# LSTM over 256 steps with a condition-generated low-rank adapter

A Trainium2 kernel in raw Bass, and a series of changes to it. Each change is traced through the code, then its result is given.

The kernel runs 32 blocks of 8 LSTM steps. In each step TensorE adds the recurrent products to PSUM banks that ScalarE has seeded from `seed`, VectorE transposes the sums with `turn` and `turn_o`, ScalarE applies tanh, and VectorE forms the cell and hidden states. The `gates` buffers alternate by step parity, while the seed and hidden-state buffers alternate by block parity. GpSimd adds the input to each block's hidden states, and TensorE, VectorE and ScalarE push the sum through the adapter whose weights are made from the condition during the first blocks. Semaphores that count steps or blocks order the engines, and the SP queue moves inputs, seeds and outputs.

## The inputs

The reference program's inputs, by name, type and shape:

~~~text
x: float32 [16, 256, 256]
cond_1024: float32 [16, 256]
L0_cond_Wx: float32 [256, 1024]
L0_cond_Wh: float32 [256, 1024]
L0_cond_b: float32 [1024]
L1_cond_base_up: float32 [256, 256]
L1_cond_base_down: float32 [256, 256]
L1_cond_ln_gamma: float32 [256]
L1_cond_ln_beta: float32 [256]
L1_cond_W1: float32 [256, 256]
L1_cond_bias1: float32 [256]
L1_cond_W2: float32 [256, 8192]
L1_cond_bias2: float32 [8192]
~~~

## The kernel

This version passes the check below. Parts that the changes do not touch are left out, as marked.

~~~python
from contextlib import ExitStack
import concourse.bass as bass
from concourse import mybir
F32 = mybir.dt.float32
ALU = mybir.AluOpType
ACT = mybir.ActivationFunctionType
AX = mybir.AxisListType
B, T, D, H = 16, 256, 256, 256
G = 4
P = 128
NQ, NM, C = 4, 2, 32
TB = 8
NBLK = T // TB
RANK = 8
GC = 3 * C
OC = NM * C
ZW = NM * GC + OC
OG = NM
XQ = NQ
XW = G * H // XQ
LN_EPS = 1e-5
QUARTERS = (2, 1, 3, 0)
W_FIRST = 7
W_COLS = D * RANK // NQ
W_HALF = W_COLS // 2
EARLY = 2
W_PLACED = 16 * NQ
N_PIECES = 8
PIECES = ((0, 0, 0, 2, 2, 4, 5, 7, 8), (0, 1, 2, 3, 4, 5, 6, 7, 8), (0, 1, 2, 3, 4, 5, 6, 7, 8))
EVACUATE_AT = (1, 3, 5, 7)
N_X = 4
WARM_UP = 4
def lstm_adapter(nc, x, cond, Wx, Wh, b, base_up, base_down, gamma, beta, W1, bias1, W2, bias2, out):
    ctx = ExitStack()
    with ctx:
        def sb(name, shape):
            return ctx.enter_context(nc.sbuf_tensor(name, shape, F32))
        def psum(name):
            return ctx.enter_context(nc.psum_tensor(name, [P, 512], F32))
        def sem(name):
            return ctx.enter_context(nc.semaphore(name))
        ident = sb("ident", [P, P])
        zeros = sb("zeros", [P, P])
        ones = sb("ones", [P, P])
        gelu_0 = sb("gelu_0", [1, 1])
        own_row = sb("own_row", [P, B])
        neg_half = sb("neg_half", [B, 1])
        b_row = sb("b_row", [1, G * H])
        wx = sb("wx", [P, NM, G * H])
        wh = sb("wh", [P, NM, G * H])
        b_all = sb("b_all", [P, G * H])
        down = sb("down", [P, NM, D])
        up_raw = sb("up_raw", [P, NM, D])
        up_t = sb("up_t", [P, 2, D])
        a1_t = sb("a1_t", [P, D])
        b2_t = sb("b2_t", [P, D])
        b1_w = sb("b1_w", [P, 2, P])
        a2_w = sb("a2_w", [P, NM, P])
        c_in = sb("c_in", [B, D])
        c_gamma = sb("c_gamma", [B, D])
        c_beta = sb("c_beta", [B, D])
        c_mid = sb("c_mid", [B, D])
        c_sq = sb("c_sq", [B, D])
        c_norm = sb("c_norm", [B, D])
        c_stat = sb("c_stat", [B, 5])
        c_t = sb("c_t", [P, 2, B])
        w1 = sb("w1", [P, 2, D])
        b1_col = sb("b1_col", [P, 2])
        hid = sb("hid", [P, 2, B])
        w2_tiles = [sb(f"w2_{n}", [P, 2, D * RANK]) for n in range(3)]
        w2 = {q: w2_tiles[n % 3] for n, q in enumerate(QUARTERS)}
        w_bias = sb("w_bias", [P, 4, W_COLS])
        w_nat = [sb(f"w_nat{i}", [P, RANK, W_COLS // RANK]) for i in range(2)]
        w_tmp = sb("w_tmp", [P, 2, D])
        x_nat = [sb(f"x_nat{i}", [P, D]) for i in range(2)]
        x_t = [sb(f"x_t{i}", [P, NM, P]) for i in range(N_X)]
        proj = [sb(f"proj{i}", [P, G * H]) for i in range(2)]
        seed = [sb(f"seed{i}", [P, TB, ZW]) for i in range(2)]
        h_first = sb("h_first", [P, NM, B])
        gates_both = [sb(f"gates{i}", [P, NM, 4 * B]) for i in range(2)]
        gates = [[g[:, m, :] for m in range(NM)] for g in gates_both]
        gate_o = sb("gate_o", [P, NM * B])
        prod_both = sb("prod", [P, NM, 2 * B])
        prod = [prod_both[:, m, :] for m in range(NM)]
        h_t = [sb(f"h_t{i}", [P, NM, TB, 32]) for i in range(2)]
        xp = [sb(f"xp{i}", [P, NM, P]) for i in range(2)]
        xp_early = [sb(f"xp_early{i}", [P, NM, P]) for i in range(EARLY)]
        lanes = range(2)
        u_own = [sb(f"u_own{i}", [P, P]) for i in lanes]
        v_own = [sb(f"v_own{i}", [P, P]) for i in lanes]
        act_t = [sb(f"act_t{i}", [P, 2, P]) for i in lanes]
        y_t = sb("y_t", [P, NM, P])
        y_nat = [[sb(f"y_nat{lane}_{i}", [P, D]) for i in range(2)] for lane in lanes]
        z_bank = [psum(f"z{m}") for m in range(NM)]
        o_bank = psum("z_o")
        aux = psum("aux")
        out_bank = psum("out_bank")
        x_bank = [psum(f"x_bank{i}") for i in range(2)]
        tanc_bank = psum("tanc")
        tanc = [tanc_bank[:, 0:B], o_bank[:, 2 * OC:2 * OC + B]]
        cell = [tanc_bank[:, B:2 * B], z_bank[1][:, 2 * GC:2 * GC + B]]
        zt = [z_bank[m][:, GC:2 * GC] for m in range(NM)]
        zt_o = o_bank[:, OC:2 * OC]
        mid_bank, up_bank = (aux, x_bank[0]), (out_bank, x_bank[1])
        consts_made = sem("consts_made")
        zeroed = sem("zeroed")
        w_loaded = {n: sem(f"{n}_loaded") for n in
                    ("wx_if", "wx_og", "wh", "b", "down", "up", "ln", "cond", "w1")}
        w2_loaded = [sem(f"w2_loaded{q}") for q in range(4)]
        w_bias_zeroed, w_bias_loaded = sem("w_bias_zeroed"), sem("w_bias_loaded")
        w_placed = [sem(f"w_placed{q}") for q in range(4)]
        wx_ready, wh_ready = sem("wx_ready"), sem("wh_ready")
        b_psum = sem("b_psum")
        b_ready = sem("b_ready")
        bits_set = sem("bits_set")
        seeds_zeroed = sem("seeds_zeroed")
        h0_psum = sem("h0_psum")
        ln_step, ln_pow = sem("ln_step"), sem("ln_pow")
        cond_t_psum, cond_t_ready = sem("cond_t_psum"), sem("cond_t_ready")
        hidden_psum, hidden_ready = sem("hidden_psum"), sem("hidden_ready")
        up_psum, up_ready = sem("up_psum"), sem("up_ready")
        w_psum, w_biased = sem("w_psum"), sem("w_biased")
        wt_psum, wt_ready = sem("wt_psum"), sem("wt_ready")
        x_loaded = [sem(f"x_loaded{i}") for i in range(2)]
        xt_psum, xt_ready = sem("xt_psum"), sem("xt_ready")
        xz_psum, xz_ready = sem("xz_psum"), sem("xz_ready")
        seed_loaded = [sem(f"seed_loaded{i}") for i in range(2)]
        both = range(NM)
        seeded = [sem(f"seeded{m}") for m in both]
        seeded_o, zo_ready = sem("seeded_o"), sem("zo_ready")
        z_ready = [sem(f"z_ready{m}") for m in both]
        gates_ready = [sem(f"gates_ready{m}") for m in both]
        prod_ready = [sem(f"prod_ready{m}") for m in both]
        cell_ready = [sem(f"cell_ready{m}") for m in both]
        tanc_ready = [sem(f"tanc_ready{m}") for m in both]
        turned = [sem(f"turned{m}") for m in both]
        turned_o = sem("turned_o")
        ht_ready = [sem(f"ht_ready{m}") for m in both]
        xp_ready = sem("xp_ready")
        u_psum, u_ready = ([sem(f"{n}{i}") for i in lanes] for n in ("u_psum", "u_ready"))
        mid_psum, act_ready = ([sem(f"{n}{i}") for i in lanes] for n in ("mid_psum", "act_ready"))
        v_psum, v_ready = ([sem(f"{n}{i}") for i in lanes] for n in ("v_psum", "v_ready"))
        out_psum, y_ready = ([sem(f"{n}{i}") for i in lanes] for n in ("out_psum", "y_ready"))
        y_psum, y_copied = ([sem(f"{n}{i}") for i in lanes] for n in ("y_psum", "y_copied"))
        stored = [[sem(f"stored{lane}_{i}") for i in range(2)] for lane in lanes]
        block = ctx.enter_context(nc.Block())
        def gate_cols(t, gate):
            quadrants = t[:, :].rearrange("p (j n) -> p j n", n=ZW)
            if gate == 2:
                return quadrants[:, :, NM * GC:ZW].rearrange("p j (m c) -> p m j c", c=C)
            place = {0: 0, 1: 1, 3: 2}[gate]
            return quadrants[:, :, 0:NM * GC].rearrange("p j (m g c) -> p g m j c", m=NM, c=C)[:, place]
        class Blk:
            def __init__(self, it, par, shift=0):
                self.k = it * 2 + par + shift
                self.par, self.turn, self.p = self.k % 2, self.k // 2, par
            def plus(self, n):
                return Blk(0, 0, self.k + n)
            def at_least(self, n):
                return self.k >= n
            def exists(self):
                return 0 <= self.k < NBLK
        def schedule(one_block):
            for pair in range(NBLK // 2):
                for par in range(2):
                    one_block(Blk(pair, par), pair < NBLK // 2 - 1)
        class Job:
            def __init__(self, blk, lane):
                self.blk, self.lane = blk, lane
                self.seq = blk.plus(-EARLY) if lane == 0 else blk
                self.xp = xp[blk.par] if lane == 0 else xp_early[blk.k]
        def follower(k):
            return Job(k.plus(-1), 0) if k.at_least(EARLY + 1) else None
        def early(k):
            n = k.k - (NBLK - 2)
            return Job(Blk(0, 0, n), 1) if 0 <= n < EARLY else None
        def deferred(k):
            return k.plus(-1).k < NBLK - 2
# ... lines 179 to 181 left out
        def _(sp):
            def load_x(f):
                first = f.k * TB
                if f.at_least(2):
                    sp.wait_ge(xt_psum, f.k - 1)
                sp.dma_start(x_nat[f.par][:, :], x[:, first:first + TB, :]).then_inc(x_loaded[f.par], 16)
            def load_seed(f):
                consumed = f.k * TB - TB
                if f.at_least(2):
                    for gone in (*seeded, seeded_o):
                        sp.wait_ge(gone, consumed)
                else:
                    sp.wait_ge(seeds_zeroed, f.k + 1)
                sp.wait_ge(xz_ready, f.k * XQ + XQ)
                for j in range(NQ):
                    sp.dma_start(seed[f.par][32 * j:32 * j + B, :, :], proj[f.par][:, ZW * j:ZW * (j + 1)])\
                      .then_inc(seed_loaded[f.par], 16)
            def store_y(a):
                first = a.blk.k * TB
                sp.wait_ge(y_copied[a.lane], a.seq.k + 1)
                sp.dma_start(out[:, first:first + TB, :], y_nat[a.lane][a.seq.par][:, :])\
                  .then_inc(stored[a.lane][a.seq.par], 16)
            by_half = "(m p) n -> p m n"
            def load_cols(dst, src, lo, src_lo, n, name):
                sp.dma_start(dst[:, :, lo:lo + n], src.rearrange(by_half, m=NM)[:, :, src_lo:src_lo + n])\
                  .then_inc(w_loaded[name], 16)
            w2_q = W2.rearrange("(k p) (q n) -> q p k n", p=P, q=4)
            def load_w2(q):
                sp.dma_start(w2[q][:, :, :], w2_q[q]).then_inc(w2_loaded[q], 16)
# ... lines 211 to 254 left out
        def _(act):
            act.wait_ge(zeroed, 1)
            act.activation(gelu_0[:, :], zeros[0:1, 0:1], ACT.Gelu)
            def evacuate_x(f):
                act.wait_ge(xt_psum, f.k + 1)
                if f.at_least(N_X):
                    act.wait_ge(xp_ready, (f.k - N_X + 1) * 2)
                act.activation(x_t[f.k % N_X][:, :, :],
                               aux[:, 0:NM * P].rearrange("p (m t) -> p m t", m=NM), ACT.Copy,
                               scale=2.0).then_inc(xt_ready, 1)
            def seed_bank(buf, s, m):
                act.activation(z_bank[m][:, 0:GC], seed[buf][:, s, GC * m:GC * (m + 1)], ACT.Copy)\
                   .then_inc(seeded[m], 1)
            def seed_o(buf, s):
                act.activation(o_bank[:, 0:OC], seed[buf][:, s, NM * GC:ZW], ACT.Copy).then_inc(seeded_o, 1)
            def gelu_mid(a):
                act.wait_ge(mid_psum[a.lane], a.seq.k + 1)
                if a.seq.at_least(1):
                    act.wait_ge(out_psum[a.lane], a.seq.k)
                act.activation(act_t[a.lane][:, :, :],
                               mid_bank[a.lane][:, 0:2 * P].rearrange("p (l t) -> p l t", l=2),
                               ACT.Gelu, scale=0.5).then_inc(act_ready[a.lane], 1)
            def copy_y(a):
                act.wait_ge(y_psum[a.lane], a.seq.k + 1)
                if a.seq.at_least(2):
                    act.wait_ge(stored[a.lane][a.seq.par], a.seq.turn * 16)
                act.activation(y_nat[a.lane][a.seq.par][:, :], up_bank[a.lane][:, 0:D], ACT.Copy).then_inc(y_copied[a.lane], 1)
            def make_weights(k, s):
                if k == 0 and s == 3:
                    act.wait_ge(w_loaded["w1"], 32)
                    act.wait_ge(hidden_psum, 1)
                    for i in range(2):
                        act.activation(hid[:, i, :], aux[:, i * B:(i + 1) * B], ACT.Gelu,
                                       bias=b1_col[:, i:i + 1]).then_inc(hidden_ready, 1)
                if k == 0 and s in (4, 5):
                    act.wait_ge(up_psum, s - 3)
                    act.activation(up_t[:, s - 4, :], out_bank[:, 0:D], ACT.Copy).then_inc(up_ready, 1)
                if k == 2 and s in (0, 4):
                    n = s // 4
                    act.wait_ge(wt_psum, n + 1)
                    act.activation((a2_w, b1_w)[n][:, :, :], aux[:, 0:2 * P].rearrange("p (l t) -> p l t", l=2),
                                   ACT.Copy).then_inc(wt_ready, 1)
            def double_g(t, lo, ready):
                act.activation(t[:, :, lo:lo + H], t[:, :, lo:lo + H], ACT.Copy, scale=2.0).then_inc(ready, 1)
            evacuate_x(Blk(0, 0))
            act.wait_ge(w_loaded["wx_og"], 16)
            double_g(wx, 3 * H, wx_ready)
            evacuate_x(Blk(0, 1))
            act.wait_ge(w_loaded["wh"], 48)
            double_g(wh, 2 * H, wh_ready)
            act.wait_ge(bits_set, 1)
            act.wait_ge(seed_loaded[0], 16 * NQ)
            for m in both:
                seed_bank(0, 0, m)
            seed_o(0, 0)
            def one_block(k, front):
                a, e, done = follower(k), early(k), follower(k.plus(-1))
                for s in range(TB):
                    n = k.k * TB + (s + 1)
                    more = s < TB - 1 or front or k.p == 0
                    ahead, s_next = (k, s + 1) if s < TB - 1 else (k.plus(1), 0)
                    def gates_of(m):
                        act.wait_ge(turned[m], n)
                        act.activation(gates[s % 2][m][:, 0:3 * B].rearrange("p (g b) -> p g b", b=B),
                                       zt[m].rearrange("p (g c) -> p g c", c=C)[:, :, 0:B], ACT.Tanh,
                                       scale=0.25).then_inc(gates_ready[m], 1)
                    def tanh_o():
                        act.wait_ge(turned_o, n)
                        act.activation(gate_o[:, :].rearrange("p (m b) -> p m b", b=B),
                                       zt_o.rearrange("p (m c) -> p m c", c=C)[:, :, 0:B], ACT.Tanh,
                                       scale=0.25)
                    def tanh_cell(m):
                        act.wait_ge(cell_ready[m], n)
                        act.activation(tanc[m], cell[m], ACT.Tanh, scale=0.5).then_inc(tanc_ready[m], 1)
                    gates_of(0)
                    if more:
                        if s == TB - 1:
                            act.wait_ge(seed_loaded[ahead.par], (ahead.turn + 1) * (16 * NQ))
                        seed_bank(ahead.par, s_next, 0)
                    gates_of(1)
                    tanh_o()
                    tanh_cell(0)
                    tanh_cell(1)
                    if more:
                        seed_bank(ahead.par, s_next, 1)
                        act.wait_ge(ht_ready[1], n + 1)
                        seed_o(ahead.par, s_next)
                    if s == 0 and not k.at_least(1):
                        evacuate_x(k.plus(2))
                    if not k.at_least(EARLY + 1):
                        make_weights(k.k, s)
                    if s == 2 and e:
                        gelu_mid(e)
                    if s == 3 and a:
                        gelu_mid(a)
                    if s == (4 if deferred(k) else 0) and done and done.seq.exists():
                        copy_y(done)
                    if s == 7 and e:
                        copy_y(e)
                    if s == (6 if a else 7) and k.plus(3).exists():
                        evacuate_x(k.plus(3))
            schedule(one_block)
            copy_y(follower(Blk(NBLK // 2 - 1, 1)))
            gelu_mid(last)
            copy_y(last)
        @block.tensor
        def _(pe):
            def transpose_x(f, halves):
                if 0 in halves:
                    pe.wait_ge(x_loaded[f.par], (f.turn + 1) * 16)
                for m in halves:
                    ins = pe.transpose(aux[:, m * P:(m + 1) * P], x_nat[f.par][:, m * P:(m + 1) * P], ident[:, :])
                if 1 in halves:
                    ins.then_inc(xt_psum, 1)
            def project(f, pieces):
                for i in pieces:
                    q, kc = i // 2, i % 2
                    if i == 0:
                        pe.wait_ge(xt_ready, f.k + 1)
                    if kc == 0 and not f.at_least(1):
                        if q == 0:
                            pe.wait_ge(w_loaded["wx_if"], 16)
                        if q == 1:
                            pe.wait_ge(b_ready, 3)
                        if q == 2:
                            pe.wait_ge(w_loaded["wx_og"], 16)
                        if q == 3:
                            pe.wait_ge(wx_ready, 1)
                    if kc == 0 and (f.at_least(1) or q >= 2):
                        pe.wait_ge(xz_ready, f.k * XQ + (q - 1))
                    ins = pe.matmul(x_bank[q % 2][:, 0:XW], x_t[f.k % N_X][:, kc, :], wx[:, kc, q * XW:(q + 1) * XW],
                                    start=(kc == 0), stop=(kc == 1))
                    if kc == 1:
                        ins.then_inc(xz_psum, 1)
            def down_rank(a):
                if a.lane == 0 and a.seq.at_least(1):
                    pe.wait_ge(v_ready[0], a.seq.k)
                pe.wait_ge(wt_ready, 2)
                pe.wait_ge(xp_ready, a.blk.k * 2 + 2)
                for m in both:
                    ins = pe.matmul(mid_bank[a.lane][:, 0:P], a2_w[:, m, :], a.xp[:, m, :],
                                    start=(m == 0), stop=(m == 1))
                ins.then_inc(u_psum[a.lane], 1)
# ... lines 398 to 410 left out
            def up_rank(a):
                pe.wait_ge(act_ready[a.lane], a.seq.k + 1)
                for l in range(2):
                    ins = pe.matmul(mid_bank[a.lane][:, 0:P], b1_w[:, l, :], act_t[a.lane][:, l, :],
                                    start=(l == 0), stop=(l == 1))
                ins.then_inc(v_psum[a.lane], 1)
# ... lines 417 to 453 left out
            def transpose_y(a, halves):
                if 0 in halves:
                    pe.wait_ge(y_ready[a.lane], a.seq.k + 1)
                for m in halves:
                    ins = pe.transpose(up_bank[a.lane][:, m * P:(m + 1) * P], y_t[:, m, :], ident[:, :])
                if 1 in halves:
                    ins.then_inc(y_psum[a.lane], 1)
# ... lines 461 to 511 left out
            for i in range(WARM_UP):
                ins = pe.matmul((*z_bank, o_bank)[i % 3][:, 0:GC], zeros[:, :], zeros[:, 0:GC], start=True, stop=True)
            ins.then_inc(bits_set, 1)
            pe.wait_ge(consts_made, 4)
# ... lines 516 to 528 left out
            def one_block(k, front):
# ... lines 530 to 532 left out
                for s in range(TB):
                    n = k.k * TB + (s + 1)
                    if s > 0:
                        h_prev = h_t[k.par][:, :, s - 1, 0:B]
                    elif k.at_least(1):
                        h_prev = h_t[1 - k.par][:, :, TB - 1, 0:B]
                    else:
                        h_prev = h_first[:, :, 0:B]
                    order = ((0, 0), (1, 0), (0, 1), (1, 1), (0, OG), (1, OG))
                    for i, (kc, m) in enumerate(order):
# ... lines 543 to 547 left out
                        for j in range(NQ):
# ... lines 549 to 552 left out
                            else:
                                unit = m * P + C * j
                                dst = z_bank[m][rows, 0:GC].rearrange("p (g c) -> p g c", c=C)
                                rhs = gates_of[:, 0:G - 1, unit:unit + C]
                            ins = pe.matmul(dst, h_prev[:, kc, :], rhs, start=False, stop=(kc == 1),
# ... lines 558 to 635 left out
        def _(dve):
            def evacuate_projection(f, q):
                dve.wait_ge(xz_psum, f.k * XQ + (q + 1))
                if q == 0 and f.at_least(2):
                    dve.wait_ge(seed_loaded[f.par], f.turn * (16 * NQ))
                units = "p (m j c) -> p m j c"
                dve.tensor_tensor(gate_cols(proj[f.par], q), x_bank[q % 2][:, 0:XW].rearrange(units, m=NM, c=C),
                                  b_all[:, q * XW:(q + 1) * XW].rearrange(units, m=NM, c=C), ALU.add)\
                   .then_inc(xz_ready, 1)
            def mask(bank, dst, done):
                dve.tensor_tensor(dst[:, :].rearrange("p (b t) -> p b t", b=B),
                                  bank[:, 0:P].rearrange("p (b t) -> p b t", b=B),
                                  own_row[:, :].unsqueeze(2).to_broadcast([P, B, TB]), ALU.mult).then_inc(done, 1)
            def mask_u(a, bank):
                dve.wait_ge(u_psum[a.lane], a.seq.k + 1)
                mask(bank, u_own[a.lane], u_ready[a.lane])
            def mask_v(a, bank):
                dve.wait_ge(v_psum[a.lane], a.seq.k + 1)
                mask(bank, v_own[a.lane], v_ready[a.lane])
            def add_residual(a):
                dve.wait_ge(out_psum[a.lane], a.seq.k + 1)
                dve.tensor_tensor(y_t[:, :, :], a.xp[:, :, :],
                                  up_bank[a.lane][:, 0:NM * P].rearrange("p (m t) -> p m t", m=NM), ALU.add)\
                   .then_inc(y_ready[a.lane], 1)
            dve.memset(zeros[:, :], 0.0).then_inc(zeroed, 1)
            for m in both:
                dve.memset(gates[0][m][:, 3 * B:4 * B], 0.0).then_inc(zeroed, 1)
            dve.wait_ge(b_psum, 1)
            dve.tensor_scalar(b_all[:, 0:2 * H], out_bank[:, :], 2.0, None, ALU.mult).then_inc(b_ready, 1)
            dve.wait_ge(b_psum, 2)
            dve.tensor_scalar(b_all[:, 2 * H:3 * H], x_bank[1][:, 0:H], 2.0, None, ALU.mult).then_inc(b_ready, 1)
            dve.tensor_scalar(b_all[:, 3 * H:4 * H], x_bank[1][:, H:2 * H], 4.0, None, ALU.mult).then_inc(b_ready, 1)
            dve.wait_ge(b_ready, 3)
            for q in range(XQ):
                evacuate_projection(Blk(0, 0), q)
            dve.wait_ge(h0_psum, 1)
            for m in both:
                dve.tensor_scalar(h_first[:, m, :], out_bank[:, m * B:(m + 1) * B], 2.0, None, ALU.mult)\
                   .then_inc(ht_ready[m], 1)
            dve.wait_ge(w_loaded["cond"], 16)
            dve.reduce_sum(c_stat[:, 0:1], c_in[:, :], AX.X).then_inc(ln_step, 1)
            dve.wait_ge(ln_step, 1)
            dve.tensor_scalar(c_stat[:, 1:2], c_stat[:, 0:1], -1.0 / D, None, ALU.mult).then_inc(ln_step, 1)
            dve.wait_ge(ln_step, 2)
            dve.tensor_scalar(c_mid[:, :], c_in[:, :], c_stat[:, 1:2], None, ALU.add).then_inc(ln_step, 1)
            dve.wait_ge(ln_step, 3)
            dve.tensor_tensor(c_sq[:, :], c_mid[:, :], c_mid[:, :], ALU.mult).then_inc(ln_step, 1)
            dve.wait_ge(ln_step, 4)
            dve.reduce_sum(c_stat[:, 2:3], c_sq[:, :], AX.X).then_inc(ln_step, 1)
            dve.wait_ge(ln_step, 5)
            dve.tensor_scalar(c_stat[:, 3:4], c_stat[:, 2:3], 1.0 / D, LN_EPS, ALU.mult, ALU.add).then_inc(ln_step, 1)
            for q in range(2):
                evacuate_projection(Blk(0, 1), q)
            dve.wait_ge(consts_made, 2)
            dve.reduce_sum(own_row[:, :], ident[:, :].rearrange("p (b r) -> p b r", b=B), AX.X).then_inc(zeroed, 1)
            def turn(m, n):
                dve.wait_ge(z_ready[m], n)
                dve.transpose(zt[m], z_bank[m][:, 0:GC]).then_inc(turned[m], 1)
            def turn_o(n):
                dve.wait_ge(zo_ready, n)
                dve.transpose(zt_o, o_bank[:, 0:OC]).then_inc(turned_o, 1)
            def cell_products(s, m, n):
                now = gates[s % 2][m]
                dve.wait_ge(gates_ready[m], n)
                dve.scalar_tensor_tensor(prod[m][:, :], now[:, 0:2 * B], 1.0, now[:, 2 * B:4 * B],
                                         ALU.add, ALU.mult).then_inc(prod_ready[m], 1)
            def new_cell(s, m, n):
                dve.wait_ge(prod_ready[m], n)
                dve.scalar_tensor_tensor(cell[m], prod[m][:, B:2 * B], 0.5,
                                         prod[m][:, 0:B], ALU.mult, ALU.add).then_inc(cell_ready[m], 1)
            def keep_cells(s):
                dve.scalar_tensor_tensor(gates_both[(s + 1) % 2][:, :, 3 * B:4 * B], prod_both[:, :, B:2 * B], 0.5,
                                         prod_both[:, :, 0:B], ALU.mult, ALU.add)
            def new_hidden(k, s, m, n):
                dve.wait_ge(tanc_ready[m], n)
                dve.scalar_tensor_tensor(h_t[k.par][:, m, s, 0:B], gate_o[:, B * m:B * (m + 1)], 1.0, tanc[m],
                                         ALU.add, ALU.mult).then_inc(ht_ready[m], 1)
            def make_weights(k, s):
                if k == 0 and s == 0:
                    dve.wait_ge(ln_pow, 1)
                    dve.wait_ge(w_loaded["ln"], 32)
                    dve.scalar_tensor_tensor(c_sq[:, :], c_mid[:, :], c_stat[:, 4:5], c_gamma[:, :],
                                             ALU.mult, ALU.mult).then_inc(ln_pow, 1)
                if k == 0 and s == 1:
                    dve.wait_ge(ln_pow, 2)
                    dve.tensor_tensor(c_norm[:, :], c_sq[:, :], c_beta[:, :], ALU.add).then_inc(ln_step, 1)
                if k == 0 and s == 2:
                    dve.wait_ge(cond_t_psum, 1)
                    dve.tensor_copy(c_t[:, :, :], aux[:, 0:2 * B].rearrange("p (k b) -> p k b", k=2))\
                       .then_inc(cond_t_ready, 1)
                if k > 0 and s % 2 == 0:
                    u = ((k - 1) * TB + s) // 2
                    n, h = divmod(u, 2)
                    dve.wait_ge(w_psum, u + 1)
                    if u == 0:
                        dve.wait_ge(w_bias_loaded, 16 * NQ)
                    if h == 0 and n >= 2:
                        dve.wait_ge(w_placed[QUARTERS[n - 2]], W_PLACED)
                    pairs = "p (d r) -> p d r"
                    dst = w_nat[n % 2][:, :, W_HALF // RANK * h:W_HALF // RANK * (h + 1)]
                    dve.tensor_tensor(dst.rearrange("p r d -> p d r"),
                                      out_bank[:, 0:W_HALF].rearrange(pairs, r=RANK),
                                      w_bias[:, QUARTERS[n], W_HALF * h:W_HALF * (h + 1)].rearrange(pairs, r=RANK),
                                      ALU.add).then_inc(w_biased, 1)
            def h_free(k):
                dve.wait_ge(xp_ready, k.k * 2 - 2)
            def one_block(k, front):
                a, e, f, done = follower(k), early(k), k.plus(2), follower(k.plus(-1))
                for s in range(TB):
                    n = k.k * TB + (s + 1)
                    turn(0, n)
                    turn(1, n)
                    cell_products(s, 0, n)
                    turn_o(n)
                    new_cell(s, 0, n)
                    cell_products(s, 1, n)
                    new_cell(s, 1, n)
                    new_hidden(k, s, 0, n)
                    keep_cells(s)
                    new_hidden(k, s, 1, n)
                    if s == 0 and a:
                        mask_u(a, mid_bank[a.lane])
                    if s == 0 and e:
                        mask_u(e, mid_bank[e.lane])
                    if s == 3 and e:
                        mask_v(e, mid_bank[e.lane])
                    if s == 4 and a:
                        if not front:
                            h_free(k.plus(1))
                        mask_v(a, mid_bank[a.lane])
                    if s == 2 and deferred(k) and done and done.seq.exists():
                        add_residual(done)
                    if not k.at_least(1) and s < 2:
                        evacuate_projection(Blk(0, 1), 2 + s)
                    if front and k.at_least(1) and s in EVACUATE_AT:
                        if s == EVACUATE_AT[-1]:
                            h_free(k.plus(1))
                        evacuate_projection(f, EVACUATE_AT.index(s))
                    if not k.at_least(1) and s in (2, 5, 6, 7):
                        evacuate_projection(f, max(0, s - 4))
                    if not k.at_least(EARLY + 1):
                        make_weights(k.k, s)
            schedule(one_block)
            mask_u(last, mid_bank[1])
            mask_v(last, mid_bank[1])
        @block.gpsimd
        def _(pool):
            pool.memset(ident[:, :], 0.0).then_inc(consts_made, 1)
            pool.wait_ge(consts_made, 1)
            pool.affine_select(out=ident[:, :], in_=ident[:, :], compare_op=ALU.not_equal, fill=1.0, base=0,
                               pattern=[[-1, P]], channel_multiplier=1).then_inc(consts_made, 1)
            pool.memset(neg_half[:, :], -0.5).then_inc(consts_made, 1)
            pool.memset(ones[:, :], 1.0).then_inc(consts_made, 1)
            def add_h(k):
                pool.wait_ge(xt_ready, k.k + 1)
                dst = xp[k.par] if k.at_least(EARLY) else xp_early[k.k]
                if k.at_least(EARLY + 2):
                    pool.wait_ge(y_psum[0], k.k - EARLY - 1)
                for m in both:
                    pool.wait_ge(ht_ready[m], k.k * TB + (TB + 1))
                    tokens = "p (b t) -> p b t"
                    pool.tensor_tensor(dst[:, m, :].rearrange(tokens, b=B),
                                       x_t[k.k % N_X][:, m, :].rearrange(tokens, b=B),
                                       h_t[k.par][:, m, :, 0:B].rearrange("p t b -> p b t"), ALU.add)\
                        .then_inc(xp_ready, 1)
            for i in range(2):
                pool.memset(seed[i][:, :, :], 0.0).then_inc(seeds_zeroed, 1)
            pool.memset(w_bias[:, :, :], 0.0).then_inc(w_bias_zeroed, 1)
            pool.wait_ge(w_bias_zeroed, 1)
            bias_q = bias2.rearrange("(q j n) -> j q n", q=4, j=NQ)
            for j in range(NQ):
                pool.dma_start(w_bias[32 * j:32 * j + B, :, :], bias_q[j].partition_broadcast(B))\
                    .then_inc(w_bias_loaded, 16)
            pool.wait_ge(ln_step, 6)
            pool.tensor_tensor(c_stat[:, 4:5], c_stat[:, 3:4], neg_half[:, :], ALU.pow).then_inc(ln_pow, 1)
            places = {0: a1_t[:, :], 1: w_tmp[:, 1, :], 2: w_tmp[:, 0, :], 3: b2_t[:, :]}
            def place_w(n):
                q, dd = QUARTERS[n], W_COLS // RANK
                pool.wait_ge(w_biased, 2 * n + 2)
                for j in range(NQ):
                    pool.dma_start(places[q][:, dd * j:dd * (j + 1)],
                                   w_nat[n % 2][32 * j:32 * j + B, :, :])\
                        .then_inc(w_placed[q], 16)
            def one_block(k, front):
                add_h(k)
                if k.k in (0, 1):
                    place_w(2 * k.k)
                    place_w(2 * k.k + 1)
            schedule(one_block)
_INS = ["x", "cond_1024", "L0_cond_Wx", "L0_cond_Wh", "L0_cond_b", "L1_cond_base_up", "L1_cond_base_down",
        "L1_cond_ln_gamma", "L1_cond_ln_beta", "L1_cond_W1", "L1_cond_bias1", "L1_cond_W2", "L1_cond_bias2"]
def kernel(**inputs):
# ... lines 828 to 833 left out
    for name in _INS:
        a = _np.ascontiguousarray(inputs[name])
        arrays[f"in_{name}"] = a
        args.append(nc.dram_tensor(f"in_{name}", a.shape, _mybir.dt.from_np(a.dtype), kind="ExternalInput").ap())
    args.append(nc.dram_tensor("out_0", (B, T, D), F32, kind="ExternalOutput").ap())
# ... lines 839 to 842 left out
~~~

## The check

Each version is built for the chip and then run in the instruction-level simulator with its race detector on. The run must end, and the outputs must be finite and agree with the reference within bounds. A version can fail by a data race (a PSUM bank conflict among them), a semaphore race, a deadlock, NaN or inf, wrong values, a read of memory that it has not written, or a refusal by the build. The simulator fills memory that was never written with NaN and refuses most reads of bytes that still belong to an earlier tile.

## Change 1, to the kernel above

~~~diff
--- before.py
+++ after.py
@@ -325,18 +325,20 @@
                                        scale=0.25)
                     def tanh_cell(m):
                         act.wait_ge(cell_ready[m], n)
-                        act.activation(tanc[m], cell[m], ACT.Tanh, scale=0.5).then_inc(tanc_ready[m], 1)
+                        act.activation(tanc[m], gates[(s + 1) % 2][m][:, 3 * B:4 * B], ACT.Tanh,
+                                       scale=0.5).then_inc(tanc_ready[m], 1)
                     gates_of(0)
                     if more:
                         if s == TB - 1:
                             act.wait_ge(seed_loaded[ahead.par], (ahead.turn + 1) * (16 * NQ))
                         seed_bank(ahead.par, s_next, 0)
                     gates_of(1)
+                    if more:
+                        seed_bank(ahead.par, s_next, 1)
                     tanh_o()
                     tanh_cell(0)
                     tanh_cell(1)
                     if more:
-                        seed_bank(ahead.par, s_next, 1)
                         act.wait_ge(ht_ready[1], n + 1)
                         seed_o(ahead.par, s_next)
                     if s == 0 and not k.at_least(1):
@@ -701,11 +703,8 @@
                                          ALU.add, ALU.mult).then_inc(prod_ready[m], 1)
             def new_cell(s, m, n):
                 dve.wait_ge(prod_ready[m], n)
-                dve.scalar_tensor_tensor(cell[m], prod[m][:, B:2 * B], 0.5,
+                dve.scalar_tensor_tensor(gates[(s + 1) % 2][m][:, 3 * B:4 * B], prod[m][:, B:2 * B], 0.5,
                                          prod[m][:, 0:B], ALU.mult, ALU.add).then_inc(cell_ready[m], 1)
-            def keep_cells(s):
-                dve.scalar_tensor_tensor(gates_both[(s + 1) % 2][:, :, 3 * B:4 * B], prod_both[:, :, B:2 * B], 0.5,
-                                         prod_both[:, :, 0:B], ALU.mult, ALU.add)
             def new_hidden(k, s, m, n):
                 dve.wait_ge(tanc_ready[m], n)
                 dve.scalar_tensor_tensor(h_t[k.par][:, m, s, 0:B], gate_o[:, B * m:B * (m + 1)], 1.0, tanc[m],
@@ -751,7 +750,6 @@
                     cell_products(s, 1, n)
                     new_cell(s, 1, n)
                     new_hidden(k, s, 0, n)
-                    keep_cells(s)
                     new_hidden(k, s, 1, n)
                     if s == 0 and a:
                         mask_u(a, mid_bank[a.lane])
~~~

The change has `new_cell` write the cell state straight into `gates[(s + 1) % 2][m]`, lets `tanh_cell` read it there, removes `keep_cells`, and issues `seed_bank(ahead.par, s_next, 1)` before `tanh_o`. Two things are to be checked: whether every read of the carried cell columns falls between the write meant for it and the next overwrite, and whether `z_bank[1]` is reseeded only after `turn(1, n)` has read it.

`new_cell(s, m, n)` writes columns 48:64 of `gates[(s + 1) % 2][m]` and raises `cell_ready[m]`. `tanh_cell(m)` waits for that count before reading them. The other reader is the next step's `cell_products`, on VectorE itself; ahead of it VectorE has passed `dve.wait_ge(tanc_ready[m], n)` in `new_hidden`, a count raised only after `tanh_cell(m)` read the landed cell. The columns are next overwritten two steps later, by which time that same wait covers the ScalarE read, and the following step's `prod_ready[m]` wait in `new_cell` covers the `cell_products` read. `gates_of(m)` writes only columns 0:48, and `TB` is 8, so parity carries across blocks. Every read meets its own value.

`turn(1, n)` reads columns 0:96 of `z_bank[1]`, writes 96:192 and then raises `turned[1]`. `gates_of(1)` waits for n there, and the moved `seed_bank` is ScalarE's next instruction. The cell no longer occupies columns 192:208, so `tanh_cell(1)` no longer reads this bank and VectorE touches it again only at the next `turn`. At `s == TB - 1` the `seed_loaded` wait stands before both seed calls. Reseeding follows the transpose.

Verdict: it passes the check.

Result: the version passed the check.

## Change 2, on top of change 1

~~~diff
--- before.py
+++ after.py
@@ -77,11 +77,9 @@
         proj = [sb(f"proj{i}", [P, G * H]) for i in range(2)]
         seed = [sb(f"seed{i}", [P, TB, ZW]) for i in range(2)]
         h_first = sb("h_first", [P, NM, B])
-        gates_both = [sb(f"gates{i}", [P, NM, 4 * B]) for i in range(2)]
-        gates = [[g[:, m, :] for m in range(NM)] for g in gates_both]
+        gates = [[sb(f"gates{i}_{m}", [P, 4 * B]) for m in range(NM)] for i in range(2)]
         gate_o = sb("gate_o", [P, NM * B])
-        prod_both = sb("prod", [P, NM, 2 * B])
-        prod = [prod_both[:, m, :] for m in range(NM)]
+        prod = [sb(f"prod{m}", [P, 2 * B]) for m in range(NM)]
         h_t = [sb(f"h_t{i}", [P, NM, TB, 32]) for i in range(2)]
         xp = [sb(f"xp{i}", [P, NM, P]) for i in range(2)]
         xp_early = [sb(f"xp_early{i}", [P, NM, P]) for i in range(EARLY)]
~~~

The change replaces the paired tensors `gates_both` and `prod_both` with a separate tensor for each buffer and half, still reached as `gates[i][m]` and `prod[m]`. Two things are to be checked: whether every use of `gates` and `prod` selects the same columns and shape as before, and whether no instruction needs both halves in one access pattern through `gates_both` or `prod_both`.

`g[:, m, :]` of a [128, 2, 64] tensor was a [128, 64] view; `gates{i}_{m}` is a [128, 64] tensor. `prod{m}` is [128, 32], as its view was. The uses slice inside one half: the memset takes 48:64, `gates_of` 0:48, `tanh_cell` and the output of `new_cell` 48:64, `cell_products` 0:32 and 32:64, and `prod[m]` is cut at 0:16 and 16:32. Only the row pitch differs, and each pattern's dim 0 steps one row of its own tensor. Start partitions stay at 0, and the total stays at 1,280 bytes per partition. The waits are indexed by m and do not mention the tensor. The selections are the same.

In the version it starts from, `new_cell` writes each half's carried cell, and `gates_both` and `prod_both` appear only where the views are built. `gates_of`, `tanh_cell`, `cell_products` and `new_cell` each take a single m. The `rearrange` in `gates_of` splits 48 columns into 3 gates of 16 within one half. `tanh_o` does span both halves, but it writes `gate_o`, which is still one tensor. No access pattern crosses the new boundary.

Verdict: it passes the check.

Result: the version passed the check.

## Change 3, on top of change 2

~~~diff
--- before.py
+++ after.py
@@ -96,7 +96,6 @@
         x_bank = [psum(f"x_bank{i}") for i in range(2)]
         tanc_bank = psum("tanc")
         tanc = [tanc_bank[:, 0:B], o_bank[:, 2 * OC:2 * OC + B]]
-        cell = [tanc_bank[:, B:2 * B], z_bank[1][:, 2 * GC:2 * GC + B]]
         zt = [z_bank[m][:, GC:2 * GC] for m in range(NM)]
         zt_o = o_bank[:, OC:2 * OC]
         mid_bank, up_bank = (aux, x_bank[0]), (out_bank, x_bank[1])
@@ -331,12 +330,11 @@
                             act.wait_ge(seed_loaded[ahead.par], (ahead.turn + 1) * (16 * NQ))
                         seed_bank(ahead.par, s_next, 0)
                     gates_of(1)
-                    if more:
-                        seed_bank(ahead.par, s_next, 1)
                     tanh_o()
                     tanh_cell(0)
                     tanh_cell(1)
                     if more:
+                        seed_bank(ahead.par, s_next, 1)
                         act.wait_ge(ht_ready[1], n + 1)
                         seed_o(ahead.par, s_next)
                     if s == 0 and not k.at_least(1):
~~~

The change deletes the `cell` views of PSUM and moves `seed_bank(ahead.par, s_next, 1)` from before `tanh_o` to after `tanh_cell(1)`. Two things are to be checked: whether nothing that ScalarE waits for before the moved call depends on that increment of `seeded[1]`, and whether `new_cell` and `tanh_cell` work without the `cell` views.

Before the moved call in step n, `seeded[1]` stands at n: one increment from the prologue and n - 1 from earlier steps. ScalarE's waits in between are `turned_o` at n and `cell_ready` at n for both halves. `gates_of(1)` has already passed, so `turn(1, n)` saw `z_ready[1]` at n, and TensorE's bank-1 sums for this step are finished. In `order` the two `OG` entries of step n feed `turn_o(n)`; they use `o_bank` and come before any matmul of step n + 1, the first to need the new seed. `cell_ready[1]` follows from `gates_ready[1]` at n, which `gates_of(1)` has raised. For block k, from 2 on, `load_seed` asks for 8k - 8, while its data is awaited at n = 8k, when the count is already 8k. No wait reaches back to the moved increment.

`new_cell` writes `gates[(s + 1) % 2][m][:, 3 * B:4 * B]` and `tanh_cell` reads the same slice under `cell_ready[m]`. Neither uses a `cell` view. `tanh_cell(1)` writes `o_bank`, so the later seed write still touches bank 1 after the `turned[1]` wait that precedes it.

Verdict: it passes the check.

Result: the version passed the check.

## Change 4, on top of change 2

~~~diff
--- before.py
+++ after.py
@@ -77,7 +77,8 @@
         proj = [sb(f"proj{i}", [P, G * H]) for i in range(2)]
         seed = [sb(f"seed{i}", [P, TB, ZW]) for i in range(2)]
         h_first = sb("h_first", [P, NM, B])
-        gates = [[sb(f"gates{i}_{m}", [P, 4 * B]) for m in range(NM)] for i in range(2)]
+        gates_of_both = [sb(f"gates{i}", [P, NM * 4 * B]) for i in range(2)]
+        gates = [[g[:, 4 * B * m:4 * B * (m + 1)] for m in range(NM)] for g in gates_of_both]
         gate_o = sb("gate_o", [P, NM * B])
         prod = [sb(f"prod{m}", [P, 2 * B]) for m in range(NM)]
         h_t = [sb(f"h_t{i}", [P, NM, TB, 32]) for i in range(2)]
@@ -96,7 +97,8 @@
         x_bank = [psum(f"x_bank{i}") for i in range(2)]
         tanc_bank = psum("tanc")
         tanc = [tanc_bank[:, 0:B], o_bank[:, 2 * OC:2 * OC + B]]
-        cell = [tanc_bank[:, B:2 * B], z_bank[1][:, 2 * GC:2 * GC + B]]
+        both_cells = z_bank[1][:, 2 * GC:2 * GC + NM * B]
+        cell = [both_cells[:, B * m:B * (m + 1)] for m in range(NM)]
         zt = [z_bank[m][:, GC:2 * GC] for m in range(NM)]
         zt_o = o_bank[:, OC:2 * OC]
         mid_bank, up_bank = (aux, x_bank[0]), (out_bank, x_bank[1])
@@ -323,20 +325,21 @@
                                        scale=0.25)
                     def tanh_cell(m):
                         act.wait_ge(cell_ready[m], n)
-                        act.activation(tanc[m], gates[(s + 1) % 2][m][:, 3 * B:4 * B], ACT.Tanh,
-                                       scale=0.5).then_inc(tanc_ready[m], 1)
+                        act.activation(tanc[m], cell[m], ACT.Tanh, scale=0.5).then_inc(tanc_ready[m], 1)
+                    def keep_cells():
+                        act.activation(gates_of_both[(s + 1) % 2][:, :].rearrange("p (m g b) -> p m g b", m=NM, b=B)
+                                       [:, :, 3, :], both_cells.rearrange("p (m b) -> p m b", b=B), ACT.Copy)
                     gates_of(0)
                     if more:
                         if s == TB - 1:
                             act.wait_ge(seed_loaded[ahead.par], (ahead.turn + 1) * (16 * NQ))
                         seed_bank(ahead.par, s_next, 0)
                     gates_of(1)
-                    if more:
-                        seed_bank(ahead.par, s_next, 1)
                     tanh_o()
                     tanh_cell(0)
                     tanh_cell(1)
                     if more:
+                        keep_cells()
                         act.wait_ge(ht_ready[1], n + 1)
                         seed_o(ahead.par, s_next)
                     if s == 0 and not k.at_least(1):
@@ -701,7 +704,7 @@
                                          ALU.add, ALU.mult).then_inc(prod_ready[m], 1)
             def new_cell(s, m, n):
                 dve.wait_ge(prod_ready[m], n)
-                dve.scalar_tensor_tensor(gates[(s + 1) % 2][m][:, 3 * B:4 * B], prod[m][:, B:2 * B], 0.5,
+                dve.scalar_tensor_tensor(cell[m], prod[m][:, B:2 * B], 0.5,
                                          prod[m][:, 0:B], ALU.mult, ALU.add).then_inc(cell_ready[m], 1)
             def new_hidden(k, s, m, n):
                 dve.wait_ge(tanc_ready[m], n)
~~~

The change puts both cells in `z_bank[1]`, joins the gate halves in `gates_of_both`, adds a ScalarE `keep_cells` that copies the cells there, and removes the in-loop call `seed_bank(ahead.par, s_next, 1)`. Two things are to be checked: whether `keep_cells` fills the columns that the next `cell_products` reads before that read, and whether `seeded[1]` reaches every count that `load_seed` and TensorE require.

`keep_cells` picks group 3 of each half, columns 48:64 and 112:128 of `gates_of_both[(s + 1) % 2]`, which are the cell columns the next `cell_products` reads. It follows both `cell_ready` waits and precedes the next `gates_of` calls on ScalarE's FIFO queue, whose `gates_ready[m]` guards that read. This place holds.

With the in-loop call gone, `seeded[1]` stays at 1 after the prologue, while `load_seed` for block 2 asks for 8. Bank 1 is also unseeded from the second step. That is a fault, but it needs a second step.

Step one already breaks. Both cells now lie in `z_bank[1]`, columns 192:224. After `turned[1]` reaches 1, ScalarE's `gates_of(1)` reads `zt[1]`, columns 96:192 of that bank. Of the two gate counts, VectorE has waited only for `gates_ready[0]`, in `cell_products(s, 0, n)`; after `turn_o` it runs `new_cell(s, 0, n)`, writing columns 192:208. Its wait for `gates_ready[1]` comes later, in `cell_products(s, 1, n)`. Nothing orders the read against the write, on all 128 partitions. The Trainium skill's page "PSUM — Partial Sum Buffer" makes such a pair a collision even at disjoint columns.

Verdict: it fails with a data race.

Result: the version failed with a data race.

~~~text
PsumBankConflict: PSUM bank conflict (core 0): DVE WRITE(z1) and the earlier Activation READ(z1) both use PSUM bank 1, partitions 0-31, and nothing orders them: the earlier instruction is Activation instruction #11 and engine DVE is only synchronized with Activation instructions through #9. Two engines may not access one 2048-byte PSUM bank within the same 32-partition quadrant at the same time, reads included and whether or not their bytes overlap (here partitions 0-127 on Activation and 0-127 on DVE): the bank is one single-ported RAM per partition and the hardware does not arbitrate. On trn2 the NEFF runs to completion and NRT reports TRAINIUM_NC_ERROR_TYPE_PSUM_COLLISION (NRT_EXEC_COMPLETED_WITH_ERR, code 1004), a colliding read can return corrupted data and a colliding Activation or DVE write is mostly dropped; measured for every pairing of a PE write, an Activation read or write and a DVE read or write in one block, clean across quadrants and across banks. Order the two with a semaphore wait, or put them on different banks. (neuron-cc's scheduler fences such pairs, in a pass concourse does not run; Tile serializes the accesses to each PSUM bank.)
[cut]
~~~
